# A change to a kernel

A Trainium2 kernel in Tile for eight cores. Each change is traced through the code before it is run; then its result is given, and at the end why.

## The inputs

From the reference program:

~~~python
kernel_name = 'mk_flamingo_gated_d1_seqx_r8_0825c8'
~~~

The reference program's inputs, by name, type and shape, before any split over the cores:

~~~text
x: bfloat16 [16, 64, 256]
ctx_1024: bfloat16 [16, 64, 128]
g_xattn: bfloat16 [1]
g_ffn: bfloat16 [1]
L0_xattn_Wq: bfloat16 [256, 2048]
L0_xattn_Wk: bfloat16 [128, 2048]
L0_xattn_Wv: bfloat16 [128, 2048]
L0_xattn_Wo: bfloat16 [2048, 256]
L0_xattn_gq: bfloat16 [128]
L0_xattn_gk: bfloat16 [128]
L0_ffn_ln1_w: bfloat16 [256]
L0_ffn_ln2_w: bfloat16 [256]
L0_ffn_wq: bfloat16 [256, 2048]
L0_ffn_wk: bfloat16 [256, 2048]
L0_ffn_wv: bfloat16 [256, 2048]
L0_ffn_wo: bfloat16 [2048, 256]
L0_ffn_gate_w: bfloat16 [16, 256]
L0_ffn_eg_w: bfloat16 [16, 176, 256]
L0_ffn_eu_w: bfloat16 [16, 176, 256]
L0_ffn_ed_w: bfloat16 [16, 256, 176]
L0_ffn_sg_w: bfloat16 [352, 256]
L0_ffn_su_w: bfloat16 [352, 256]
L0_ffn_sd_w: bfloat16 [256, 352]
~~~

## The kernel

This version passes the check below.

~~~python
import ml_dtypes
import numpy as np
import concourse.bass as bass
from concourse import mybir
from concourse.libnrt import PhysicalAddress, get_dma_mask_from_physical, logical_to_physical_core_id
BF = mybir.dt.bfloat16
F32 = mybir.dt.float32
ACT = mybir.ActivationFunctionType
ALU = mybir.AluOpType
AX = mybir.AxisListType
ET = mybir.EngineType
R8 = ("core_a", "core_b", "hbm")
def input_shard_spec():
    return {
        "x": (R8, None, None),
        "ctx_1024": (R8, None, None),
        "L0_ffn_eg_w": (R8, None, None),
        "L0_ffn_eu_w": (R8, None, None),
        "L0_ffn_ed_w": (R8, None, None),
    }
def kernel(tc, ins, outs):
    nc = tc.nc
    with (
        tc.sbuf_pool(name="w", bufs=1) as W,
        tc.sbuf_pool(name="a", bufs=1) as A,
        tc.sbuf_pool(name="d", bufs=5) as D,
        tc.sbuf_pool(name="m", bufs=5) as M,
        tc.psum_pool(name="pp", bufs=5) as PP,
        tc.psum_pool(name="ps", bufs=2) as PS,
        tc.psum_pool(name="po", bufs=1) as PO,
        tc.manual_schedule(engines={ET.PE, ET.SP, ET.Activation, ET.DVE, ET.Pool}),
    ):
        body(tc, nc, ins, outs, W, A, D, M, PP, PS, PO)
def body(tc, nc, ins, outs, W, A, D, M, PP, PS, PO):
    out = outs[0]
    groups = [list(range(8))]
    GR = [(0, 4), (4, 8), (8, 12), (12, 16)]
    gqn = A.tile([2, 128], BF, name="gqn")
    nc.gpsimd.dma_start(out=gqn[0:1, :], in_=ins["L0_xattn_gq"].rearrange("(o p) -> o p", o=1))
    nc.gpsimd.dma_start(out=gqn[1:2, :], in_=ins["L0_xattn_gk"].rearrange("(o p) -> o p", o=1))
    ident = A.tile([128, 128], BF, name="ident")
    nc.gpsimd.memset(ident[:], 0.0)
    nc.gpsimd.affine_select(out=ident[:], in_=ident[:], pattern=[[-1, 128]], compare_op=ALU.not_equal,
                            fill=1.0, base=0, channel_multiplier=1)
    gg = A.tile([128, 2], BF, name="gg")
    nc.gpsimd.dma_start(out=gg[:, 0:1], in_=ins["g_xattn"].rearrange("(o p) -> o p", o=1).broadcast_to([128, 1]))
    nc.gpsimd.dma_start(out=gg[:, 1:2], in_=ins["g_ffn"].rearrange("(o p) -> o p", o=1).broadcast_to([128, 1]))
    ones = A.tile([128, 64], BF, name="ones")
    nc.vector.memset(ones[:], 1.0)
    eps = A.tile([128, 4], F32, name="eps")
    for i, v in enumerate((1e-5, 1e-11, 128e-5, 1e-6)):
        nc.vector.memset(eps[:, i:i + 1], v)
    nc.scalar.preload_act_table_set("natural_log_exp_and_others")
    ctx = A.tile([128, 128], BF, name="ctx")
    nc.sync.dma_start(out=ctx[:], in_=ins["ctx_1024"].rearrange("b s c -> (b s) c"))
    xt = A.tile([128, 256], BF, name="xt")
    nc.sync.dma_start(out=xt[:], in_=ins["x"].rearrange("b s c -> (b s) c"))
    def ld_n(name, parts, kk):
        w = 2048 // parts
        v = ins[name].rearrange("(k p) n -> p k n", p=128)
        ts = [W.tile([128, kk, w], BF, name=f"{name}_{i}") for i in range(parts)]
        return ts, lambda i: nc.sync.dma_start(out=ts[i][:], in_=v[:, :, i * w:(i + 1) * w])
    def load_n(name, parts, kk):
        ts, ld = ld_n(name, parts, kk)
        for i in range(parts):
            ld(i)
        return ts
    def load_o(name):
        ts = [W.tile([128, 8, 256], BF, name=f"{name}_{i}") for i in range(2)]
        v = ins[name].rearrange("(h p) n -> p h n", p=128)
        return ts, [lambda i=i: nc.sync.dma_start(out=ts[i][:], in_=v[:, i * 8:(i + 1) * 8, :]) for i in range(2)]
    Wk, ld_Wk = ld_n("L0_xattn_Wk", 4, 1)
    Wq, ld_Wq = ld_n("L0_xattn_Wq", 4, 2)
    ld_Wk(0)
    ld_Wk(1)
    ld_Wq(0)
    ld_Wk(2)
    ld_Wq(1)
    ld_Wk(3)
    ld_Wq(2)
    ld_Wq(3)
    Wv = load_n("L0_xattn_Wv", 2, 1)
    Wo, ld_Wo = load_o("L0_xattn_Wo")
    wo, ld_wo = load_o("L0_ffn_wo")
    parn = A.tile([4, 128], BF, name="parn")
    gate = A.tile([16, 256], BF, name="gate")
    mf = np.where(np.tril(np.ones((64, 64))) > 0, 0.0, -1e9).astype(ml_dtypes.bfloat16)
    mtab = nc.inline_tensor(np.concatenate([mf, mf], 0))
    mask = A.tile([128, 64], BF, name="mask")
    egn = W.tile([128, 2, 3, 256], BF, name="egn")
    edn = W.tile([128, 2, 384], BF, name="edn")
    pid = nc.sync.partition_id()
    eg = ("L0_ffn_eg_w", "L0_ffn_eu_w")
    sg = ("L0_ffn_sg_w", "L0_ffn_su_w")
    edv = ins["L0_ffn_ed_w"].rearrange("e (k p) i -> p e k i", p=128)
    wq, wk = ([W.tile([128, 2, 1024], BF, name=f"{nm}{i}") for i in range(2)] for nm in ("wq", "wk"))
    def ld_qk(t, nm, i):
        return nc.sync.dma_start(out=t[i][:], in_=ins[nm].rearrange("(k p) n -> p k n", p=128)[:, :, i * 1024:(i + 1) * 1024])
    def ld_eg(m):
        nc.sync.dma_start(out=egn[:, m, 0:2, :], in_=ins[eg[m]][:, 0:128, :].rearrange("e p d -> p e d"))
    def ld_eg2(m):
        for x in range(2):
            nc.sync.dma_start(out=egn[x * 64:x * 64 + 48, m, 2, :], in_=ins[eg[m]][x, 128:176, :])
            nc.sync.dma_start(out=egn[x * 64 + 48:x * 64 + 64, m, 2, :], in_=ins[sg[m]][bass.ds(pid * 32 + x * 16, 16), :])
    def ld_ed(x):
        nc.sync.dma_start(out=edn[:, :, x * 128:(x + 1) * 128], in_=edv[:, x, :, 0:128])
        nc.sync.dma_start(out=edn[:, :, 256 + x * 64:256 + x * 64 + 48], in_=edv[:, x, :, 128:176])
        nc.sync.dma_start(out=edn[:, :, 256 + x * 64 + 48:256 + x * 64 + 64],
                          in_=ins["L0_ffn_sd_w"][:, bass.ds(pid * 32 + x * 16, 16)].rearrange("(k p) i -> p k i", p=128))
    ld_Wo[0]()
    ld_eg(0)
    ld_eg(1)
    ld_Wo[1]()
    ld_eg2(0)
    ld_qk(wq, "L0_ffn_wq", 0)
    ld_eg2(1)
    ld_qk(wk, "L0_ffn_wk", 0)
    ld_ed(0)
    nc.sync.dma_start(out=parn[0:2, :], in_=ins["L0_ffn_ln1_w"].rearrange("(k p) -> k p", p=128))
    nc.sync.dma_start(out=parn[2:4, :], in_=ins["L0_ffn_ln2_w"].rearrange("(k p) -> k p", p=128))
    ld_qk(wq, "L0_ffn_wq", 1)
    ld_ed(1)
    nc.sync.dma_start(out=mask[:], in_=mtab[:, :])
    last_qk = ld_qk(wk, "L0_ffn_wk", 1)
    nc.sync.dma_start(out=gate[:], in_=ins["L0_ffn_gate_w"][:, :])
    wv = load_n("L0_ffn_wv", 2, 2)
    sgn = W.tile([96, 2, 256], BF, name="sgn")
    nc.sync.dma_start(out=sgn[:, 0, :], in_=ins["L0_ffn_sg_w"][256:352, :])
    nc.sync.dma_start(out=sgn[:, 1, :], in_=ins["L0_ffn_su_w"][256:352, :])
    sdn = W.tile([128, 2, 96], BF, name="sdn")
    nc.sync.dma_start(out=sdn[:], in_=ins["L0_ffn_sd_w"][:, 256:352].rearrange("(k p) i -> p k i", p=128))
    ld_wo[0]()
    ld_wo[1]()
    tg = A.tile([128, 2], F32, name="tg")
    t_e = A.tile([128, 2], F32, name="t_e")
    t_s = A.tile([128, 2], F32, name="t_s")
    def tanh_abs():
        nc.gpsimd.tensor_scalar(out=t_s[:], in0=gg[:], scalar1=0.0, scalar2=2.0, op0=ALU.is_ge, op1=ALU.mult)
        nc.gpsimd.tensor_scalar(out=t_s[:], in0=t_s[:], scalar1=-1.0, scalar2=None, op0=ALU.add)
        nc.gpsimd.tensor_mul(t_e[:], gg[:], t_s[:])
    def tanh_exp():
        nc.scalar.activation(t_e[:], t_e[:], ACT.Exp, scale=-2.0)
    def tanh_dve(i):
        if i == 0:
            nc.vector.tensor_scalar(out=tg[:], in0=t_e[:], scalar1=1.0, scalar2=None, op0=ALU.add)
        else:
            nc.vector.reciprocal(tg[:], tg[:])
    def tanh_pool():
        nc.gpsimd.tensor_scalar(out=t_e[:], in0=t_e[:], scalar1=-1.0, scalar2=1.0, op0=ALU.mult, op1=ALU.add)
        nc.gpsimd.tensor_mul(t_e[:], t_e[:], t_s[:])
        nc.gpsimd.tensor_mul(tg[:], tg[:], t_e[:])
    def tp_tile(n, w):
        t = PS.tile([128, n * w], BF, name="tp", tag="s")
        return t[:].rearrange("p (n w) -> p n w", n=n)
    def warm(n, rows=128):
        w = PP.tile([128, 512], F32, name="warm", tag="mm")
        for _ in range(n):
            nc.tensor.matmul(w[0:64, :], lhsT=ones[:], rhs=ones[:, 0:1].broadcast_to([128, 512]),
                             start=True, stop=True)
    def copy(eng, out, in_):
        if eng == "a":
            nc.scalar.copy(out, in_)
        else:
            nc.vector.tensor_copy(out, in_)
    def stats(src, key):
        st = A.tile([128, 6], F32, name=f"st{key}")
        mv = A.tile([128, 2], F32, name=f"mv{key}")
        nc.vector.bn_stats(st[:], src)
        nc.vector.bn_aggr(mv[:], st[:])
        return mv
    def rsqrt(src, scale, bias, key, n=1):
        r = A.tile([128, n], F32, name=f"rs{key}")
        nc.scalar.activation(r[:], src, ACT.Ln, scale=scale, bias=bias)
        nc.scalar.activation(r[:], r[:], ACT.Exp, scale=-0.5)
        return r
    def transpose2(src, key):
        dst = A.tile([128, 2, 128], BF, name=f"T{key}")
        ps = tp_tile(2, 128)
        for k in range(2):
            nc.tensor.transpose(ps[:, k, :], src[:, k * 128:(k + 1) * 128], ident[:])
        nc.scalar.copy(dst[:], ps)
        return dst
    mhalf = A.tile([128, 1], F32, name="mhalf")
    nc.gpsimd.memset(mhalf[:], -0.5)
    def rsqrt_g(src, scale, bias, key):
        r = A.tile([128, 1], F32, name=f"rg{key}")
        nc.gpsimd.tensor_scalar(out=r[:], in0=src, scalar1=scale, scalar2=bias, op0=ALU.mult, op1=ALU.add)
        nc.gpsimd.tensor_tensor(out=r[:], in0=r[:], in1=mhalf[:], op=ALU.pow)
        return r
    def transpose_diag(src, scale, key, wcol, engs):
        dst = A.tile([128, 2, 128], BF, name=f"T{key}")
        dg = A.tile([128, 128], BF, name=f"dg{key}")
        nc.vector.tensor_scalar(out=dg[:], in0=ident[:], scalar1=scale, scalar2=None, op0=ALU.mult)
        def go():
            for k in range(2):
                ps = PS.tile([128, 128], F32, name="tpd", tag="s")
                nc.tensor.matmul(ps[:], lhsT=src[:, k * 128:(k + 1) * 128], rhs=dg[:], start=True, stop=True)
                w = par[:, wcol + k:wcol + k + 1]
                if engs[k] == "d":
                    nc.vector.tensor_scalar(out=dst[:, k, :], in0=ps[:], scalar1=w, scalar2=None, op0=ALU.mult)
                else:
                    nc.scalar.activation(dst[:, k, :], ps[:], ACT.Copy, scale=w)
            return dst
        return go
    mv0 = stats(xt[:], "0")
    h0 = A.tile([128, 256], BF, name="h0")
    gqf = A.tile([128, 2], F32, name="gqf")
    gqk = A.tile([128, 1], F32, name="gqk")
    ctxT = A.tile([128, 1, 128], BF, name="ctxT")
    warm(4)
    ctp = tp_tile(1, 128)
    nc.tensor.transpose(ctp[:, 0, :], ctx[:], ident[:])
    nc.scalar.copy(ctxT[:], ctp)
    rs0 = rsqrt(mv0[:, 1:2], 1.0, eps[:, 0:1], "0")
    warm(2)
    every = [A.tile([128, 3 + i, 256], BF, name=f"every{i}") for i in range(2)]
    for i in range(2):
        nc.gpsimd.memset(every[i][:], 0.0)
    cs = [A.tile([128, 4, 128], BF, name=f"cs{i}") for i in range(6)]
    for i in (4, 5):
        nc.gpsimd.memset(cs[i][:], 1.0)
    wall = [W.tile([128, 8, 768], BF, name=f"wall{c}") for c in range(3)]
    weights = tc.collective(replica_groups=groups, shared_outs=[w[:] for w in wall], sems=3)
    cc = weights.__enter__()
    tanh_abs()
    nc.vector.tensor_scalar(out=h0[:], in0=xt[:], scalar1=mv0[:, 0:1], scalar2=rs0[:, 0:1],
                            op0=ALU.subtract, op1=ALU.mult)
    kT = A.tile([128, 16, 128], BF, name="kT")
    ksq = A.tile([128, 16, 128], BF, name="ksq")
    def proj_K(g):
        ps = PP.tile([128, 4, 128], F32, name="ps", tag="mm")
        for j in range(4):
            h = g * 4 + j
            nc.tensor.matmul(ps[:, j, :], lhsT=Wk[h // 4][:, 0, (h % 4) * 128:(h % 4 + 1) * 128], rhs=ctxT[:, 0, :],
                             start=True, stop=True)
        def kt():
            nc.vector.tensor_scalar(out=kT[:, g * 4:g * 4 + 4, :], in0=ps[:], scalar1=gqk[:, 0:1], scalar2=None,
                                    op0=ALU.mult)
        return kt, lambda: nc.scalar.activation(ksq[:, g * 4:g * 4 + 4, :], ps[:], ACT.Square)
    def proj_T(w, hT, dst, g, eng):
        ps = PP.tile([128, 4, 128], F32, name="ps", tag="mm")
        for j in range(4):
            h = g * 4 + j
            per = 16 // len(w)
            for k in range(2):
                nc.tensor.matmul(ps[:, j, :], lhsT=w[h // per][:, k, (h % per) * 128:(h % per + 1) * 128],
                                 rhs=hT[:, k, :], start=(k == 0), stop=(k == 1))
        return lambda: copy(eng, dst[:, g * 4:g * 4 + 4, :], ps[:])
    def proj_V(wsrc, aT, kk, dst, g, b, eng):
        ps = PP.tile([128, 4, 128], F32, name="ps", tag="mm")
        for k in range(kk):
            for p in range(2):
                w = wsrc[g][:, k, :].rearrange("p (h t d) -> p t h d", t=2, d=128)[:, p, :, :]
                nc.tensor.matmul(ps[p * 64:(p + 1) * 64, :, :], lhsT=aT[:, k, b * 64:(b + 1) * 64], rhs=w,
                                 start=(k == 0), stop=(k == kk - 1), skip_group_check=True)
        d = dst[:, b, g * 4:(g + 1) * 4, :]
        return lambda: copy(eng, d, ps[:])
    def scores(qT, kTt, gr, masked):
        h0_, h1_ = gr
        n = h1_ - h0_
        s = PS.tile([128, n, 64], F32, name="s", tag="s")
        if masked:
            for b in range(2):
                nc.tensor.matmul(s[b * 64:(b + 1) * 64, :, :], lhsT=ident[:, b * 64:(b + 1) * 64],
                                 rhs=mask[:].unsqueeze(1).broadcast_to([128, n, 64]), start=True, stop=False,
                                 skip_group_check=True)
        for j in range(n):
            h = h0_ + j
            for b in range(2):
                nc.tensor.matmul(s[b * 64:(b + 1) * 64, j, :], lhsT=qT[:, h, b * 64:(b + 1) * 64],
                                 rhs=kTt[:, h, b * 64:(b + 1) * 64], start=not masked, stop=True,
                                 skip_group_check=True)
        return s
    def p_transpose(P):
        pt = tp_tile(2, 128)
        for j in range(2):
            nc.tensor.transpose(pt[:, j, :], P[:, 2 * j:2 * j + 2, :], ident[:])
        pts = D.tile([128, 2, 128], BF, name="pts", tag="pts")
        return pts, lambda eng="a": copy(eng, pts[:], pt)
    def pv(g, pts, V, oT, tgs=None):
        gr = GR[g]
        n = (gr[1] - gr[0]) // 2
        opp = [PP.tile([128, n, 128], F32, name=f"ops{p}", tag="mm") for p in range(2)]
        for hp in range(n):
            for b in range(2):
                for p in range(2):
                    nc.tensor.matmul(opp[p][:, hp, b * 64:(b + 1) * 64],
                                     lhsT=V[p * 64:(p + 1) * 64, b, gr[0] // 2 + hp, :],
                                     rhs=pts[p * 64:(p + 1) * 64, hp, b * 64:(b + 1) * 64],
                                     start=True, stop=True)
        oTv = oT[:, gr[0]:gr[1], :].rearrange("p (h t) q -> p t h q", t=2)
        def ev():
            if tgs is None:
                nc.vector.tensor_copy(oTv[:, 0, :, :], opp[0][:])
                nc.scalar.copy(oTv[:, 1, :, :], opp[1][:])
            else:
                nc.vector.tensor_scalar(out=oTv[:, 0, :, :], in0=opp[0][:], scalar1=tgs, scalar2=None, op0=ALU.mult)
                nc.scalar.activation(oTv[:, 1, :, :], opp[1][:], ACT.Copy, scale=tgs)
        return ev
    def oproj(oT, wo_t, o_ps, gr, stop=False):
        for h in range(*gr):
            nc.tensor.matmul(o_ps[:], lhsT=oT[:, h, :], rhs=wo_t[h // 8][:, h % 8, :], start=False,
                             stop=stop and h == gr[1] - 1, skip_group_check=True)
    def bc(t, n):
        return t[:].unsqueeze(2).broadcast_to([128, n, 64])
    def exp_(S, scale):
        P = D.tile([128, 4, 64], BF, name="P", tag="P")
        nc.scalar.activation(P[:], S[:], ACT.Exp, scale=scale)
        return P
    def sums(P, sm):
        nc.vector.tensor_reduce(out=sm, in_=P[:], axis=AX.X, op=ALU.add)
    def recip(sm):
        nc.vector.reciprocal(sm, sm)
    def norm(eng, P, sm):
        Pn = D.tile([128, 4, 64], BF, name="Pn", tag="Pn")
        eng.tensor_mul(Pn[:], P[:], sm.unsqueeze(2).broadcast_to([128, 4, 64]))
        return Pn
    qT = A.tile([128, 16, 128], BF, name="qT")
    qsq = A.tile([128, 16, 128], BF, name="qsq")
    Rk = A.tile([128, 16, 64], F32, name="Rk")
    rq = A.tile([128, 16], F32, name="rq")
    def rk_make(g):
        ps = PS.tile([128, 8, 64], F32, name="rkp", tag="s")
        for b in range(2):
            nc.tensor.matmul(ps[b * 64:(b + 1) * 64, :, :], lhsT=ones[:, 0:64],
                             rhs=ksq[:, g * 8:(g + 1) * 8, b * 64:(b + 1) * 64], start=True, stop=True,
                             skip_group_check=True)
        def act():
            nc.scalar.activation(Rk[:, g * 8:(g + 1) * 8, :], ps[:], ACT.Ln, scale=1.0 / 128, bias=eps[:, 0:1])
            nc.scalar.activation(Rk[:, g * 8:(g + 1) * 8, :], Rk[:, g * 8:(g + 1) * 8, :], ACT.Exp, scale=-0.5)
        return act
    def qsq_make(eng, g):
        d = qT[:, g * 4:g * 4 + 4, :]
        eng.tensor_mul(qsq[:, g * 4:g * 4 + 4, :], d, d)
    def rq_make(gr):
        sqp = PO.tile([128, gr[1] - gr[0]], F32, name="sqp", tag="o")
        for h in range(*gr):
            nc.tensor.matmul(sqp[:, h - gr[0]:h - gr[0] + 1], lhsT=qsq[:, h, :], rhs=ones[:, 0:1], start=True, stop=True)
        r = rq[:, gr[0]:gr[1]]
        nc.scalar.activation(r, sqp[:], ACT.Ln, scale=1.0, bias=eps[:, 2:3])
        nc.scalar.activation(r, r, ACT.Exp, scale=-0.5)
    def s_mul(g, s):
        S = D.tile([128, 4, 64], F32, name="S", tag="S")
        nc.vector.tensor_mul(S[:], s[:], Rk[:, GR[g][0]:GR[g][1], :])
        return S
    def s_max(S):
        mx = D.tile([128, 4], F32, name="mx", tag="mx")
        nc.vector.reduce_max(mx[:], S[:], axis=AX.X)
        return mx
    def s_sub(S, mx, eng=nc.vector):
        eng.tensor_sub(S[:], S[:], bc(mx, 4))
    def soft0_b(g, S, eng):
        eng.tensor_mul(S[:], S[:], rq[:, GR[g][0]:GR[g][1]].unsqueeze(2).broadcast_to([128, 4, 64]))
    own = [W.tile([128, 768], BF, name=f"own{c}") for c in range(3)]
    gT = W.tile([128, 2, 16], BF, name="gT")
    def own_t(c, eng="a"):
        ps = PP.tile([128, 6, 128], BF, name="tpe", tag="mm")
        for m in range(2):
            for k in range(2):
                nc.tensor.transpose(ps[:, m * 2 + k, :], egn[:, m, c, k * 128:(k + 1) * 128], ident[:])
        for k in range(2):
            nc.tensor.transpose(ps[:, 4 + k, :], edn[:, k, c * 128:(c + 1) * 128], ident[:])
        return lambda: copy(eng, own[c][:].rearrange("p (a j) -> p a j", a=6), ps[:])
    V0 = A.tile([128, 2, 8, 128], BF, name="V0")
    par = A.tile([128, 4], F32, name="par")
    oT = A.tile([128, 16, 128], BF, name="oT0")
    V = nc.vector
    G = nc.gpsimd
    k0, sq0 = proj_K(0)
    gqp = tp_tile(1, 2)
    nc.tensor.transpose(gqp[:, 0, :], gqn[:], ident[0:2, 0:2])
    V.tensor_copy(gqf[:], gqp[:, 0, :])
    V.tensor_mul(gqk[:], gqf[:, 0:1], gqf[:, 1:2])
    sq0()
    k0()
    h0T = transpose2(h0, "0")
    k1, sq1 = proj_K(1)
    sq1()
    k1()
    q0 = proj_T(Wq, h0T, qT, 0, "a")
    q0()
    r0 = rk_make(0)
    r0()
    q1 = proj_T(Wq, h0T, qT, 1, "d")
    q1()
    qsq_make(G, 0)
    qsq_make(G, 1)
    k2, sq2 = proj_K(2)
    k2()
    k3, sq3 = proj_K(3)
    sq3()
    sq2()
    tanh_exp()
    s0 = scores(qT, kT, GR[0], False)
    S0 = s_mul(0, s0)
    q2 = proj_T(Wq, h0T, qT, 2, "a")
    q2()
    s1 = scores(qT, kT, GR[1], False)
    S1 = s_mul(1, s1)
    tanh_dve(0)
    warm(1)
    r1 = rk_make(1)
    r1()
    k3()
    tanh_dve(1)
    x0 = s_max(S0)
    x1_ = s_max(S1)
    s_sub(S0, x0)
    qsq_make(G, 2)
    tanh_pool()
    q3 = proj_T(Wq, h0T, qT, 3, "a")
    rq_make((0, 8))
    q3()
    s2 = scores(qT, kT, GR[2], False)
    S2 = s_mul(2, s2)
    soft0_b(0, S0, G)
    s_sub(S1, x1_, G)
    soft0_b(1, S1, G)
    x2_ = s_max(S2)
    qsq_make(V, 3)
    v00 = proj_V(Wv, ctxT, 1, V0, 0, 0, "a")
    v01 = proj_V(Wv, ctxT, 1, V0, 0, 1, "a")
    v00()
    warm(3)
    s3 = scores(qT, kT, GR[3], False)
    S3 = s_mul(3, s3)
    s_sub(S2, x2_)
    x3 = s_max(S3)
    sm = A.tile([128, 16], F32, name="sm0")
    P0 = exp_(S0, 1.0)
    warm(1)
    rq_make((8, 16))
    s_sub(S3, x3)
    soft0_b(2, S2, G)
    soft0_b(3, S3, G)
    v10 = proj_V(Wv, ctxT, 1, V0, 1, 0, "a")
    v11 = proj_V(Wv, ctxT, 1, V0, 1, 1, "a")
    P1 = exp_(S1, 1.0)
    v01()
    sums(P0, sm[:, 0:4])
    recip(sm[:, 0:4])
    Pn0 = norm(G, P0, sm[:, 0:4])
    P2 = exp_(S2, 1.0)
    P3 = exp_(S3, 1.0)
    sums(P1, sm[:, 4:8])
    recip(sm[:, 4:8])
    Pn1 = norm(G, P1, sm[:, 4:8])
    sums(P2, sm[:, 8:12])
    sums(P3, sm[:, 12:16])
    recip(sm[:, 8:16])
    Pn2 = norm(G, P2, sm[:, 8:12])
    Pn3 = norm(V, P3, sm[:, 12:16])
    o0 = PO.tile([128, 256], F32, name="o0", tag="o")
    nc.tensor.matmul(o0[:], lhsT=ident[:], rhs=xt[:], start=True, stop=False, skip_group_check=True)
    warm(4)
    pts0, e0 = p_transpose(Pn0)
    v10()
    e0()
    warm(2)
    pts1, e1 = p_transpose(Pn1)
    v11()
    e1()
    tg0 = tg[:, 0:1]
    pv(0, pts0, V0, oT, tg0)()
    pts3, e3 = p_transpose(Pn3)
    e3()
    pv(1, pts1, V0, oT, tg0)()
    pts2, e2 = p_transpose(Pn2)
    e2("d")
    oproj(oT, Wo, o0, GR[0])
    pv(3, pts3, V0, oT, tg0)()
    pv(2, pts2, V0, oT, tg0)()
    oproj(oT, Wo, o0, GR[1])
    oproj(oT, Wo, o0, GR[3])
    oproj(oT, Wo, o0, GR[2], True)
    parp = tp_tile(1, 4)
    nc.tensor.transpose(parp[:, 0, :], parn[:], ident[0:4, 0:4])
    ow0 = own_t(0)
    ow1 = own_t(1, "d")
    mv1 = stats(o0[:], "1")
    c1 = rsqrt(mv1[:, 1:2], 1.0 + 1e-6, eps[:, 1:2], "c1")
    rs1 = rsqrt_g(mv1[:, 1:2], 1.0, 1e-5, "1")
    h1 = A.tile([128, 256], BF, name="h1")
    nc.vector.tensor_scalar(out=h1[:], in0=o0[:], scalar1=mv1[:, 0:1], scalar2=None, op0=ALU.subtract)
    nc.vector.tensor_copy(par[:], parp[:, 0, :])
    x1 = A.tile([128, 256], F32, name="x1")
    nc.scalar.copy(x1[:], o0[:])
    ow2 = own_t(2, "d")
    h1T = transpose_diag(h1, c1[:, 0:1], "1", 0, "da")()
    ow0()
    ow1()
    ow2()
    warm(1)
    hid = A.tile([128, 256], F32, name="hid")
    hh_ = A.tile([128, 2, 256], BF, name="hidp")
    nc.gpsimd.tensor_scalar(out=hid[:], in0=x1[:], scalar1=mv1[:, 0:1], scalar2=rs1[:, 0:1],
                            op0=ALU.subtract, op1=ALU.mult)
    nc.gpsimd.tensor_copy(hh_[:, 0, :], hid[:])
    nc.gpsimd.tensor_sub(hh_[:, 1, :], hid[:], hh_[:, 0, :])
    incs = []
    for c in range(3):
        incs.append(cc.remote_dma_broadcast_einops(wall[c][:], own[c][:], remote_sem=cc.sems[c],
                                                   repeat="R p f -> S p R f"))
        if c == 0:
            tc.add_manual_dep(cc.last_trigger.ins, last_qk.ins.name,
                              mybir.DependencyInfo(mybir.DependencyClass.Sync, mybir.DependencyReason.DATA),
                              reason="weights of the attention go first")
    for c in range(3):
        cc.wait_inc(cc.sems[c], incs[c], acquire=[wall[c][:]])
    weights.__exit__(None, None, None)
    q2 = A.tile([128, 16, 128], BF, name="q2")
    k2 = A.tile([128, 16, 128], BF, name="k2")
    sc = float(1.0 / np.sqrt(128.0))
    def s_mask(s):
        S = D.tile([128, 4, 64], F32, name="S", tag="S")
        nc.vector.tensor_tensor(out=S[:], in0=s[:], in1=mask[:].unsqueeze(1).broadcast_to([128, 4, 64]), op=ALU.add)
        return S
    V2 = A.tile([128, 2, 8, 128], BF, name="V2")
    sm = A.tile([128, 16], F32, name="sm1")
    oT = A.tile([128, 16, 128], BF, name="oT1")
    o1 = PO.tile([128, 256], F32, name="o1", tag="o")
    proj_T(wq, h1T, q2, 0, "a")()
    proj_T(wk, h1T, k2, 0, "d")()
    proj_T(wq, h1T, q2, 1, "a")()
    proj_T(wk, h1T, k2, 1, "a")()
    s0 = scores(q2, k2, GR[0], False)
    S0 = s_mask(s0)
    proj_T(wq, h1T, q2, 2, "a")()
    s1 = scores(q2, k2, GR[1], False)
    x0 = s_max(S0)
    s_sub(S0, x0)
    S1 = s_mask(s1)
    P0 = exp_(S0, sc)
    x1m = s_max(S1)
    s_sub(S1, x1m, G)
    proj_T(wk, h1T, k2, 2, "a")()
    proj_T(wq, h1T, q2, 3, "a")()
    proj_T(wk, h1T, k2, 3, "a")()
    s2 = scores(q2, k2, GR[2], False)
    sums(P0, sm[:, 0:4])
    S2 = s_mask(s2)
    recip(sm[:, 0:4])
    x2m = s_max(S2)
    Pn0 = norm(G, P0, sm[:, 0:4])
    v00 = proj_V(wv, h1T, 2, V2, 0, 0, "a")
    P1 = exp_(S1, sc)
    v00()
    s_sub(S2, x2m, G)
    s3 = scores(q2, k2, GR[3], False)
    S3 = s_mask(s3)
    sums(P1, sm[:, 4:8])
    x3m = s_max(S3)
    recip(sm[:, 4:8])
    s_sub(S3, x3m)
    Pn1 = norm(G, P1, sm[:, 4:8])
    v01 = proj_V(wv, h1T, 2, V2, 0, 1, "a")
    v01()
    pts0, e0 = p_transpose(Pn0)
    P2 = exp_(S2, sc)
    e0()
    P3 = exp_(S3, sc)
    v10 = proj_V(wv, h1T, 2, V2, 1, 0, "a")
    v11 = proj_V(wv, h1T, 2, V2, 1, 1, "a")
    pts1, e1 = p_transpose(Pn1)
    e1()
    for k in range(2):
        nc.tensor.matmul(o1[:], lhsT=ident[:], rhs=hh_[:, k, :], start=(k == 0), stop=False, skip_group_check=True)
    sums(P2, sm[:, 8:12])
    sums(P3, sm[:, 12:16])
    recip(sm[:, 8:16])
    Pn2 = norm(G, P2, sm[:, 8:12])
    Pn3 = norm(nc.vector, P3, sm[:, 12:16])
    v10()
    v11()
    pv(0, pts0, V2, oT)()
    ev1 = pv(1, pts1, V2, oT)
    pts3, e3 = p_transpose(Pn3)
    e3("d")
    ev1()
    pts2, e2 = p_transpose(Pn2)
    e2()
    oproj(oT, wo, o1, GR[0])
    pv(3, pts3, V2, oT)()
    pv(2, pts2, V2, oT)()
    oproj(oT, wo, o1, GR[1])
    oproj(oT, wo, o1, GR[3])
    oproj(oT, wo, o1, GR[2], True)
    sgT = W.tile([128, 2, 2, 96], BF, name="sgT")
    sdT = W.tile([96, 2, 128], BF, name="sdT")
    def shared_t():
        ps = PP.tile([128, 6, 128], BF, name="tps", tag="mm")
        for m in range(2):
            for k in range(2):
                nc.tensor.transpose(ps[:, m * 2 + k, 0:96], sgn[:, m, k * 128:(k + 1) * 128], ident[0:96, 0:96])
        for k in range(2):
            nc.tensor.transpose(ps[0:96, 4 + k, :], sdn[:, k, :], ident[:])
        copy("d", sgT[:].rearrange("p m k j -> p (m k) j"), ps[:, 0:4, 0:96])
        go = transpose_diag(t, r2[:, 0:1], "t", 2, "dd")
        gps = PS.tile([128, 2, 16], BF, name="tpg", tag="s")
        for k in range(2):
            nc.tensor.transpose(gps[:, k, :], gate[:, k * 128:(k + 1) * 128], ident[0:16, 0:16])
        copy("d", gT[:], gps[:])
        return go, lambda: copy("d", sdT[:], ps[0:96, 4:6, :])
    junk = A.tile([128, 256], F32, name="junk")
    ss2 = A.tile([128, 1], F32, name="ss2")
    nc.scalar.activation(junk[:], o1[:], ACT.Square, accum_out=ss2[:])
    r2 = rsqrt(ss2[:], 1.0 / 256, eps[:, 3:4], "r2")
    t = A.tile([128, 256], BF, name="t")
    nc.vector.tensor_copy(t[:], o1[:])
    nc.scalar.preload_act_table_set("silu_and_others")
    tdt, sdt = shared_t()
    warm(2)
    tT = tdt()
    sdt()
    cw = A.tile([128, 16], BF, name="cw")
    base = A.tile([128, 256], F32, name="base")
    def router():
        top = A.tile([128, 8], F32, name="top")
        nc.vector.max(top[:], lg[:])
        lx = A.tile([128, 16], F32, name="lx")
        nc.vector.tensor_scalar(out=lx[:], in0=lg[:], scalar1=top[:, 0:1], scalar2=None, op0=ALU.subtract)
        th = A.tile([128, 16], F32, name="th")
        nc.scalar.activation(th[:], lx[:], ACT.Tanh, scale=0.5)
        mk = A.tile([128, 16], F32, name="mk")
        nc.vector.tensor_scalar(out=mk[:], in0=lg[:], scalar1=top[:, 5:6], scalar2=None, op0=ALU.is_ge)
        hh_early(0)
        nc.vector.scalar_tensor_tensor(out=base[:], in0=o1[:], scalar=tg[:, 1:2], in1=x1[:], op0=ALU.mult, op1=ALU.add)
        den = A.tile([128, 16], F32, name="den")
        nc.vector.tensor_scalar(out=den[:], in0=th[:], scalar1=-1.0, scalar2=1.0, op0=ALU.mult, op1=ALU.add)
        nc.vector.reciprocal(den[:], den[:])
        ex = A.tile([128, 16], F32, name="ex")
        nc.vector.scalar_tensor_tensor(out=ex[:], in0=th[:], scalar=1.0, in1=mk[:], op0=ALU.add, op1=ALU.mult)
        nc.vector.tensor_mul(ex[:], ex[:], den[:])
        es = A.tile([128, 1], F32, name="es")
        nc.vector.tensor_reduce(out=es[:], in_=ex[:], axis=AX.X, op=ALU.add)
        nc.vector.reciprocal(es[:], es[:])
        nc.vector.tensor_scalar(out=cw[:], in0=ex[:], scalar1=es[:, 0:1], scalar2=None, op0=ALU.mult)
    mo = [PO.tile([128, 128], F32, name="mo0", tag="o"), None]
    parts = [[None]] + [[(c, r) for r in range(q * 4, q * 4 + 4)] for c in range(3) for q in range(2)]
    parts = parts[:6] + [parts[6][:2], parts[6][2:]]
    np_ = len(parts)
    state = {}
    def cs_of(i):
        if i < 6:
            return cs[i - 1][:]
        return cs[5][:, (i - 6) * 2:(i - 6) * 2 + 2, :]
    def gu_mm(i, ks):
        part = parts[i]
        rows = 96 if part[0] is None else 128
        n = len(part)
        if i not in state:
            state[i] = [None, None, PP.tile([128, n, 128], F32, name="up", tag="mm"), rows,
                        PP.tile([128, n, 128], F32, name="gp", tag="mm")]
        up, gp = state[i][2], state[i][4]
        for m, dst in ((0, gp), (1, up)):
            for j, rc in enumerate(part):
                for k in ks:
                    l = sgT[:, m, k, :] if rc is None else \
                        wall[rc[0]][:, rc[1], m * 256 + k * 128:m * 256 + (k + 1) * 128]
                    nc.tensor.matmul(dst[0:rows, j, :], lhsT=l, rhs=tT[:, k, :], start=(k == 0), stop=(k == 1),
                                     skip_group_check=True)
    def gu_act(i):
        n = len(parts[i])
        rows, gp = state[i][3:5]
        si = M.tile([128, n, 128], BF, name="si", tag="si")
        nc.scalar.activation(si[0:rows], gp[0:rows], ACT.Silu)
        state[i][0] = M.tile([128, n, 128], BF, name="hh", tag="hh")
        state[i][1] = si
    def gu(i):
        gu_mm(i, (0, 1))
        gu_act(i)
    def hh_early(i):
        hh, si, up, rows = state[i][0:4]
        nc.vector.tensor_mul(hh[0:rows], up[0:rows], si[0:rows])
    def hh_cs(i):
        hh = state[i][0]
        nc.vector.tensor_mul(hh[:], hh[:], cs_of(i))
    def hh_late(i):
        hh, si, up, rows = state[i][0:4]
        nc.vector.tensor_mul(hh[:], up[:], cs_of(i))
        nc.vector.tensor_mul(hh[:], hh[:], si[:])
    def cwm(i):
        cp = PS.tile([128, 4, 128], F32, name="cp", tag="s")
        for j, (c, r) in enumerate(parts[i]):
            nc.tensor.matmul(cp[:, j, :], lhsT=cw[:, 2 * r + c:2 * r + c + 1].broadcast_to([128, 128]), rhs=ident[:],
                             start=True, stop=True)
        nc.scalar.copy(cs[i - 1][:], cp[:])
    def down(i, hs=(0, 1)):
        for h in hs:
            if mo[h] is None:
                mo[h] = PP.tile([128, 128], F32, name="mo1", tag="mm")
            for j, rc in enumerate(parts[i]):
                if rc is None:
                    l, r_ = state[i][0][0:96, 0, :], sdT[:, h, :]
                else:
                    l = state[i][0][:, j, :]
                    r_ = wall[rc[0]][:, rc[1], 512 + h * 128:512 + (h + 1) * 128]
                nc.tensor.matmul(mo[h][:], lhsT=l, rhs=r_, start=(i == 0),
                                 stop=(i == np_ - 1 and j == len(parts[i]) - 1), skip_group_check=True)
    lg = PS.tile([128, 16], F32, name="lg", tag="s")
    nc.tensor.matmul(lg[:], lhsT=tT[:, 0, :], rhs=gT[:, 0, :], start=True, stop=False)
    gu_mm(0, (0,))
    nc.tensor.matmul(lg[:], lhsT=tT[:, 1, :], rhs=gT[:, 1, :], start=False, stop=True)
    gu_mm(0, (1,))
    gu_act(0)
    router()
    gu(1)
    hh_early(1)
    gu(2)
    hh_early(2)
    gu(3)
    cwm(1)
    down(0)
    cwm(2)
    hh_early(3)
    hh_cs(1)
    hh_cs(2)
    gu(4)
    cwm(3)
    down(1)
    cwm(4)
    hh_early(4)
    hh_cs(3)
    for q in range(2):
        nc.gpsimd.tensor_copy(cs[4 + q][0:48], cs[q][0:48])
        nc.gpsimd.tensor_copy(cs[4 + q][64:112], cs[2 + q][64:112])
    gu(5)
    down(2)
    hh_cs(4)
    gu(6)
    hh_late(5)
    down(3)
    gu(7)
    hh_late(6)
    down(4)
    hh_late(7)
    down(5)
    down(6, (0,))
    down(7, (0,))
    down(6, (1,))
    down(7, (1,))
    fin = A.tile([128, 256], BF, name="fin")
    for h in range(2):
        c = slice(h * 128, (h + 1) * 128)
        nc.vector.scalar_tensor_tensor(out=fin[:, c], in0=mo[h][:], scalar=tg[:, 1:2], in1=base[:, c],
                                       op0=ALU.mult, op1=ALU.add)
    ov = out.rearrange("(r b) s c -> (b s) r c", r=8)
    nc.sync.dma_start(out=ov[:, 0, :], in_=fin[:])
    part_of = [None, (0, 0), (0, 1), (0, 2), (1, 0), (1, 1), (1, 2), (1, 3)]
    with tc.collective(replica_groups=groups, shared_outs=[e[:] for e in every], sems=2, stream="fin") as cc:
        for arm in tc.SwitchCoreId([ET.Pool]):
            me = arm.logical % 8
            ph = [logical_to_physical_core_id(arm.logical - me + r, arm.node_id_4, trn_type="TRN2") for r in range(8)]
            masks = [get_dma_mask_from_physical(p, ph[0]) for p in ph]
            root = PhysicalAddress.from_phys(ph[0])
            if me:
                i, j = part_of[me]
                cc.remote_dma(every[i][:, j, :], fin[:], remote_sem=cc.sems[i], pid=root.pnc,
                              routing_id=root.rid, dma_engine_mask=masks[me])
            else:
                cc.wait_entry_barrier(synchronizes=[e[:] for e in every])
                cc.wait_inc(cc.sems[0], sum(m.bit_count() for m in masks[1:4]), acquire=[every[0][:]])
                cc.wait_inc(cc.sems[1], sum(m.bit_count() for m in masks[4:]), acquire=[every[1][:]])
    nc.sync.dma_start(out=ov[:, 1:4, :], in_=every[0][:])
    nc.sync.dma_start(out=ov[:, 4:8, :], in_=every[1][:])
~~~

## The check

Each version is built for the chip and then run in the instruction-level simulator with its race detector on. The run must end, and the outputs must be finite and agree with the reference within bounds. A version can fail by a data race, a semaphore race, a deadlock, NaN or inf, wrong values, a read of memory that it has not written, or a refusal by the build. The simulator fills memory that was never written with NaN and refuses most reads of bytes that still belong to an earlier tile. Tile gives a tile its slot at its first write; tiles of one tag take their slots in the order in which the code first writes them, while other ready work may be reordered; a deadlock over slots is found when the kernel is built.

## Change 1, to the kernel above

~~~diff
--- before.py
+++ after.py
@@ -97,7 +97,9 @@
     def ld_qk(t, nm, i):
         return nc.sync.dma_start(out=t[i][:], in_=ins[nm].rearrange("(k p) n -> p k n", p=128)[:, :, i * 1024:(i + 1) * 1024])
     def ld_eg(m):
-        nc.sync.dma_start(out=egn[:, m, 0:2, :], in_=ins[eg[m]][:, 0:128, :].rearrange("e p d -> p e d"))
+        for x in range(2):
+            nc.sync.dma_start(out=egn[x * 64:(x + 1) * 64, m, 0:2, :],
+                              in_=ins[eg[m]][x, 0:128, :].rearrange("(c p) d -> p c d", p=64))
     def ld_eg2(m):
         for x in range(2):
             nc.sync.dma_start(out=egn[x * 64:x * 64 + 48, m, 2, :], in_=ins[eg[m]][x, 128:176, :])
@@ -216,8 +218,8 @@
     every = [A.tile([128, 3 + i, 256], BF, name=f"every{i}") for i in range(2)]
     for i in range(2):
         nc.gpsimd.memset(every[i][:], 0.0)
-    cs = [A.tile([128, 4, 128], BF, name=f"cs{i}") for i in range(6)]
-    for i in (4, 5):
+    cs = [A.tile([128, 4, 128], BF, name=f"cs{i}") for i in range(4)]
+    for i in (2, 3):
         nc.gpsimd.memset(cs[i][:], 1.0)
     wall = [W.tile([128, 8, 768], BF, name=f"wall{c}") for c in range(3)]
     weights = tc.collective(replica_groups=groups, shared_outs=[w[:] for w in wall], sems=3)
@@ -359,7 +361,10 @@
             for k in range(2):
                 nc.tensor.transpose(ps[:, m * 2 + k, :], egn[:, m, c, k * 128:(k + 1) * 128], ident[:])
         for k in range(2):
-            nc.tensor.transpose(ps[:, 4 + k, :], edn[:, k, c * 128:(c + 1) * 128], ident[:])
+            cols = edn[:, k, 256:384]
+            if c < 2:
+                cols = edn[:, k, 0:256].rearrange("p (e c j) -> p c e j", e=2, c=2)[:, c, :, :]
+            nc.tensor.transpose(ps[:, 4 + k, :], cols, ident[:])
         return lambda: copy(eng, own[c][:].rearrange("p (a j) -> p a j", a=6), ps[:])
     V0 = A.tile([128, 2, 8, 128], BF, name="V0")
     par = A.tile([128, 4], F32, name="par")
@@ -642,8 +647,8 @@
     state = {}
     def cs_of(i):
         if i < 6:
-            return cs[i - 1][:]
-        return cs[5][:, (i - 6) * 2:(i - 6) * 2 + 2, :]
+            return cs[(0, 1, 0, 1, 2)[i - 1]][:]
+        return cs[3][:, (i - 6) * 2:(i - 6) * 2 + 2, :]
     def gu_mm(i, ks):
         part = parts[i]
         rows = 96 if part[0] is None else 128
@@ -679,12 +684,13 @@
         hh, si, up, rows = state[i][0:4]
         nc.vector.tensor_mul(hh[:], up[:], cs_of(i))
         nc.vector.tensor_mul(hh[:], hh[:], si[:])
-    def cwm(i):
+    def cwm(q):
         cp = PS.tile([128, 4, 128], F32, name="cp", tag="s")
-        for j, (c, r) in enumerate(parts[i]):
-            nc.tensor.matmul(cp[:, j, :], lhsT=cw[:, 2 * r + c:2 * r + c + 1].broadcast_to([128, 128]), rhs=ident[:],
-                             start=True, stop=True)
-        nc.scalar.copy(cs[i - 1][:], cp[:])
+        for j in range(4):
+            r = q * 4 + j
+            nc.tensor.matmul(cp[:, j, :], lhsT=cw[:, 2 * r:2 * r + 2].unsqueeze(2).broadcast_to([128, 2, 64]),
+                             rhs=ident[:], start=True, stop=True)
+        nc.scalar.copy(cs[q][:], cp[:])
     def down(i, hs=(0, 1)):
         for h in hs:
             if mo[h] is None:
@@ -709,21 +715,19 @@
     gu(2)
     hh_early(2)
     gu(3)
+    cwm(0)
+    down(0)
     cwm(1)
-    down(0)
-    cwm(2)
     hh_early(3)
     hh_cs(1)
     hh_cs(2)
     gu(4)
-    cwm(3)
+    for q in range(2):
+        nc.gpsimd.tensor_copy(cs[2 + q][0:48], cs[q][0:48])
+        nc.gpsimd.tensor_copy(cs[2 + q][64:112], cs[q][64:112])
     down(1)
-    cwm(4)
     hh_early(4)
     hh_cs(3)
-    for q in range(2):
-        nc.gpsimd.tensor_copy(cs[4 + q][0:48], cs[q][0:48])
-        nc.gpsimd.tensor_copy(cs[4 + q][64:112], cs[2 + q][64:112])
     gu(5)
     down(2)
     hh_cs(4)
~~~

### Trace

1. Hunks in order.
   - `ld_eg`: one DMA per `m` becomes two, each filling 64 partitions of `egn[:, m, 0:2, :]`.
   - `cs`: six tiles become four, and the memset to 1.0 moves from indices 4, 5 to 2, 3.
   - `own_t`: for `c < 2` the down-weight transpose reads a strided view of `edn`.
   - `cs_of`: new index map.
   - `cwm`: takes `q`; its stationary operand becomes a `[128, 2, 64]` broadcast, with one PSUM tile of tag "s" per call.
   - Tail schedule: four `cwm` calls become two, and the Pool copies move ahead of `down(1)`.

2. `ld_eg` shapes. For x=0, `out=egn[0:64, m, 0:2, :]` is [64, 2, 256]. `ins[eg[m]][0, 0:128, :]` is [128, 256], and `"(c p) d -> p c d"` with p=64 gives [64, 2, 256]. For x=1 the destination is partitions 64..127. The destination takes its partitions from dim 0 only, and the regrouping is on the DRAM side, which is what the Trainium skill's "DMA: Bandwidth & Descriptors" asks for. Together the two DMAs cover all 128 partitions of chunks 0 and 1, and `ld_eg2` still fills chunk 2 (48+16+48+16 rows). Every byte that `own_t` reads from `egn` is therefore written under the same name.

3. What the new layout means. Before, `egn[p, m, c]` was hidden row p of local expert c. Now, for c in {0, 1}, partition x*64+p holds expert x, hidden row c*64+p. The gate and up columns of `own[c]` thus follow j = x*64+p. Does the down part follow the same order?

4. `edn[:, k, 0:256]` still holds expert e in columns e*128..e*128+127, by the unchanged `edn[:, :, x * 128:(x + 1) * 128]`. The view `"p (e c j) -> p c e j"` with e=2, c=2 makes j=64. Index c selects columns e*128 + c*64 + j. For c=0 these are 0..63 and 128..191; for c=1 they are 64..127 and 192..255. After the transpose, partition e*64+j is expert e, hidden c*64+j, which is the gate/up order of step 3. For c=2, `edn[:, k, 256:384]` equals the old `c*128` slice. `down` multiplies `state[i][0][:, j, :]` by `wall[c][:, r, 512+...]` on the same hidden order, so the contraction agrees.

5. Legality of the strided transpose input. It is [128, 2, 64] bf16 with steps 128 and 1 and the partitions in dim 0. The unchanged `p_transpose` already gives a [128, 2, 64] operand, `P[:, 2 * j:2 * j + 2, :]`, though that one is contiguous. The skill says each later dim of an operand is a step along the partition, so the pattern can be expressed. Fast Weight Load names a column-step range of -1,023 to 1,024; the steps here are 1 and 128. What code generation does with a two-step stationary pattern is not printed, so no fault can be based on it.

6. `cwm(q)`. For r = q*4+j, `cw[:, 2 * r:2 * r + 2].unsqueeze(2).broadcast_to([128, 2, 64])` has column m equal to `cw[:, 2r + m//64]`. With `rhs=ident`, out[m, n] = cw[n, 2r + m//64]: the token weight of expert 2r on partitions 0..63 and of 2r+1 on 64..127. That matches step 3. At q=1, j=3, r=7 the columns are 14 and 15, inside `cw`'s 16. The output `cp[:, j, :]` is 128 fp32, and four of them fill one 2 KiB bank. Each matmul starts and stops by itself. The second one's `first_mm` clears only bits, not the first one's data, and nothing accumulates further. Operands are bf16 on both sides.

7. `cs_of`. `parts[1..5]` are (c0,q0), (c0,q1), (c1,q0), (c1,q1), (c2,q0); parts 6 and 7 are halves of (c2,q1). The tuple `(0, 1, 0, 1, 2)` gives cs 0, 1, 0, 1, 2, so q matches in each. Parts 6 and 7 take `cs[3][:, 0:2]` and `cs[3][:, 2:4]`, shape [128, 2, 128], equal to their `hh`.

8. Chunk 2 weights. Partitions 0..47 need expert 2r, 64..111 need 2r+1, and 48..63 and 112..127 (shared) need 1.0. The copies take `cs[q][0:48]` and `cs[q][64:112]`, which hold exactly those experts. The rest keeps 1.0 from `for i in (2, 3)`. `cs[0]` and `cs[1]` lose no memset, since only 4 and 5 had one, and `nc.scalar.copy(cs[q][:], cp[:])` fills them whole.

9. Could a reader precede its writer after the move? In code order: `cwm(0)`, `down(0)`, `cwm(1)`, `hh_cs(1)` on cs0, `hh_cs(2)` on cs1, Pool copies, `hh_cs(3)`, `hh_cs(4)`, then `hh_late(5)` on cs2. Each read is traced after its write, and Tile inserts the waits. Nothing rewrites cs0 or cs1. The Pool copies touch SBUF only and keep partitions in place.

10. Slots. Tag "s" has two: `lg` is read only by `router`, and both `cp` tiles come later. `cp(1)` waits at worst for `lg`, whose last DVE reader precedes the production of `cw`. Fewer `cp` tiles remain than before. Tag "mm" has five, first-written gp0, up0, gp1, up1, gp2, up2, gp3, up3, mo1, gp4. The Silu of part 0, `hh_early(0)`, the Silu of part 1 and `hh_early(1)` free four slots, enough for up2, gp3, up3 and mo1; all of these stand earlier on ACT or DVE and need no later PE work. gp2, freed by the Silu of part 2, and up2, freed by `hh_early(2)`, leave two more, enough for gp4 and up4. No cycle. Tag "hh" has five: hh5 is written in `hh_late(5)` and needs `down(0)`, already issued on PE.

11. Removed blocks. `cwm(3)` and `cwm(4)` carried no hand-written waits, and nobody reads `cs[4]` or `cs[5]` now. The collective, its semaphores and `last_qk` are unchanged. SBUF shrinks by two 1 KiB-per-partition tiles, and PSUM stays at 5+2+1 banks.

12. Weighing. Layout, weights and order agree in every trip that was run, and no fault was found. The riskiest new accesses are the two-step stationary patterns in `own_t` and `cwm`, which are supported by the [128, 2, 64] operand already in `p_transpose` and by the operand encoding the skill gives. The remaining doubt is a build check on them. The forecast is a pass.

Verdict before the run: it passes the check (chance of passing: 85 in 100).

### Result

The version was refused by the build.

~~~text
AssertionError: matmul: the stationary operand (lhsT) lowers to [[768, 128], [128, 2], [1, 64]], which must be a [K, M] pattern with exactly one free dimension (got 3 dims including the partition dim); slice or rearrange lhsT so its free dims merge (the compiler back end: "RHS AP can only have one free dimension")
~~~

## Trying a fix

The message is about a stationary operand with two free dims. Its partition step 768 is the row of `edn` (2 * 384), and `[128, 2], [1, 64]` is the view that change 1 put into `own_t` for `c < 2`: blocks of 64 columns, 128 apart, cannot merge. Step 5 let it pass because of `p_transpose`, whose `P` slice is contiguous and does merge. The same slip stands in `cwm`: `cw[:, 2 * r:2 * r + 2]` broadcast to [128, 2, 64] has free steps 1 and 0. A repair must keep the half-and-half expert order with one free dim per stationary operand. `ld_ed` can place the 64-column blocks side by side, since a DMA slices freely; `cwm` can fill each 64-partition half from one column, as `rk_make` writes its halves.

~~~diff
--- before.py
+++ after.py
@@ -106,5 +106,7 @@
             nc.sync.dma_start(out=egn[x * 64 + 48:x * 64 + 64, m, 2, :], in_=ins[sg[m]][bass.ds(pid * 32 + x * 16, 16), :])
     def ld_ed(x):
-        nc.sync.dma_start(out=edn[:, :, x * 128:(x + 1) * 128], in_=edv[:, x, :, 0:128])
+        for c in range(2):
+            nc.sync.dma_start(out=edn[:, :, c * 128 + x * 64:c * 128 + (x + 1) * 64],
+                              in_=edv[:, x, :, c * 64:(c + 1) * 64])
         nc.sync.dma_start(out=edn[:, :, 256 + x * 64:256 + x * 64 + 48], in_=edv[:, x, :, 128:176])
         nc.sync.dma_start(out=edn[:, :, 256 + x * 64 + 48:256 + x * 64 + 64],
@@ -362,8 +364,5 @@
                 nc.tensor.transpose(ps[:, m * 2 + k, :], egn[:, m, c, k * 128:(k + 1) * 128], ident[:])
         for k in range(2):
-            cols = edn[:, k, 256:384]
-            if c < 2:
-                cols = edn[:, k, 0:256].rearrange("p (e c j) -> p c e j", e=2, c=2)[:, c, :, :]
-            nc.tensor.transpose(ps[:, 4 + k, :], cols, ident[:])
+            nc.tensor.transpose(ps[:, 4 + k, :], edn[:, k, c * 128:(c + 1) * 128], ident[:])
         return lambda: copy(eng, own[c][:].rearrange("p (a j) -> p a j", a=6), ps[:])
     V0 = A.tile([128, 2, 8, 128], BF, name="V0")
@@ -689,6 +688,8 @@
         for j in range(4):
             r = q * 4 + j
-            nc.tensor.matmul(cp[:, j, :], lhsT=cw[:, 2 * r:2 * r + 2].unsqueeze(2).broadcast_to([128, 2, 64]),
-                             rhs=ident[:], start=True, stop=True)
+            for e in range(2):
+                nc.tensor.matmul(cp[e * 64:(e + 1) * 64, j, :],
+                                 lhsT=cw[:, 2 * r + e:2 * r + e + 1].broadcast_to([128, 64]),
+                                 rhs=ident[:], start=True, stop=True, skip_group_check=True)
         nc.scalar.copy(cs[q][:], cp[:])
     def down(i, hs=(0, 1)):
~~~

Columns c*128 + x*64 + j of `edn` now hold expert x, hidden row c*64 + j, so the plain slice gives the gate and up order. Each `cwm` matmul reads one broadcast column and writes 64 partitions; eight cover the bank, and none accumulates, so clearing bits is harmless. Two more loads join the SP queue, with no more space taken. The remaining risk is a fault elsewhere that the refusal hid; the slot order shows none. Chance of passing: 90 in 100.

The patched version passed the check.

The patched version passed; it was not run on a chip. The patch cures the fault: the `own_t` and `cwm` stationary operands now have one free dim each, and the regrouped hidden order and the four `cs` tiles stay. It gives up one matmul per expert pair, so `cwm` issues 16 again over its two calls, and the loading of each expert's 128 down columns in one DMA. Both places were mended in one run, so the `cwm` operand was never refused by itself.

## Why change 1 failed

The transpose computes `in.T @ identity`, so its input is the stationary operand. The rule that decides, exactly one free dimension for `lhsT` once the free dims have been merged, comes from the message. The kernel before the change kept it: `own_t` took 128 adjacent columns of `edn`, and `cwm` repeated a single column of `cw` 128 times, one free dim of step 0.

On a chip. The build refuses this version, so no program exists and nothing reaches a chip.

The trace in hindsight. Step 5 had the right operand and the right steps, "with steps 128 and 1", and closed it wrongly. The two blocks that `p_transpose` reads are adjacent, so they merge into one run of 128. The step noted "though that one is contiguous", which is the very difference that matters, and did not try the merge on the new view.

It also used the Fast Weight Load range, which speaks of one column step, as if it covered a pair of steps. Its third support, that an operand may have several later dims and so "the pattern can be expressed", holds for operands in general; the message gives the stationary operand a narrower limit.

Step 6 worked out the values that `unsqueeze(2).broadcast_to([128, 2, 64])` delivers and did not test its lowered pattern at all. Step 12 then called both patterns supported, though it did leave the remaining doubt on a build check of them.

Comparing these operands with the old stationary ones, each one free dim after merging, would have shown both as new in kind. The layout algebra of steps 3, 4 and 6 recounts correctly, and the patched version keeps that order and passes.

To carry over. When a change gives a matmul or transpose a rearranged or broadcast stationary operand, write its steps and counts and check that the free dims merge into one; a contiguous slice of several blocks is no precedent for a strided or repeated one.
